# A change to a kernel

A Trainium2 kernel in raw Bass. Each change is traced through the code before it is run; then its result is given, and at the end why.

## The inputs

From the reference program:

~~~python
kernel_name = 'mk_seq_preln_d1_jaxref_r2_0b256b'
~~~

The reference program's inputs, by name, type and shape:

~~~text
L0_attn_x: float32 [8, 2048, 512]
L0_attn_A_log: float32 [512, 16]
L0_attn_D: float32 [512]
L0_attn_x_proj_w: float32 [96, 512]
L0_attn_dt_proj_w: float32 [512, 64]
L0_attn_dt_proj_b: float32 [512]
L0_ffn_weight_q: int8 [512, 512]
L0_ffn_weight_scale: float32 [512]
L0_ffn_bias: float32 [512]
~~~

## The kernel

This version passes the check below. Parts that the changes do not touch are left out, as marked.

~~~python
import concourse.bass as bass
from concourse import mybir
from contextlib import ExitStack
PERIOD = 1000
PLACES = {
        "act_b": (-254, -225, -223, -180, -180, -169, -139, -106, -105, -62, -29, 24, 33, 33, 72, 72, 108,
        108, 146, 157, 241, 241, 241, 241, 252, 361, 367, 382, 382, 385, 401, 518, 554, 554, 554, 555, 564,
        565, 582, 590, 675, 700),
        "add_b": (1370,),
        "add_c": (2141,),
        "aggr0": (-1134,),
        "amax": (1155,),
        "ascale": (1263,),
        "b_c": (-452,),
        "bc_out": (-478,),
        "bias_p": (20000, 20001, 20002, 20003),
        "carry": (32, 51, 110, 154, 208, 294, 329, 354, 528, 560, 594, 645, 663, 754, 829, 932),
        "centre": (1370, 1370, 1371, 1380),
        "d_t": (-442, -407, -375, -369),
        "decay": (-186, -185, -149, -113, -61, -58, -33, -7, -6, 30, 37, 37, 37, 37, 62, 62, 62, 109, 129,
        139, 142, 142, 142, 142, 180, 197, 197, 197, 222, 222, 222, 280, 280, 284, 299, 303, 347, 347, 414,
        470, 472, 509, 515, 515, 520, 530, 530, 537, 600, 633, 635, 635, 662, 662, 662, 662, 662, 662, 662,
# ... lines 23 to 79 left out
FIRST = {
# ... lines 81 to 152 left out
LAST = {
# ... lines 154 to 196 left out
def build(nc, cs, dg, b4, x, a_log, d_skip, wxp, wdt, dt_b, wq, ws, bias, out):
# ... lines 198 to 202 left out
    ALU = mybir.AluOpType
    ACT = mybir.ActivationFunctionType
    B, LB, D, NS = x.shape[0], 2048, 512, 16
    L = 512
    T = L // 128
    KB = D // 128
    NCH = B * LB // L
    CPB = LB // L
    END = NCH - 1
    MAGIC = 12582912.0
    NX = 4
    ROWS = {2: 4, 5: 4, 8: 4, 11: 4, 14: 4, 15: 2}
    DIAG = tuple(ROWS)
    SCALED = tuple(n for n in range(NS) if ROWS.get(n, 0) < T)
    BYACT = tuple((n, j) for n in SCALED for j in range(ROWS.get(n, 0), T))
    NPB = 3
    NXP = 1
    NXA = T - NXP
    NB, NDG = len(SCALED), len(DIAG)
    W = NDG * T * 128
    NA, ND, NG, NR = 7, 3, 2, 4
    xf = x.rearrange("b l d -> (b l) d")
    of = out.rearrange("b l d -> (b l) d")
    AX = mybir.AxisListType
    ctx = ExitStack()
    with ctx:
        def sb(name, shape, dt=fp32):
            return ctx.enter_context(nc.sbuf_tensor(name, shape, dt))
        def ps(name, shape, dt=fp32):
            return ctx.enter_context(nc.psum_tensor(name, shape, dt))
        def sem(name):
            return ctx.enter_context(nc.semaphore(name))
        X = [sb(f"X{i}", [128, T, D]) for i in range(NX)]
        XN = [sb(f"XN{i}", [128, T, D]) for i in range(2)]
        DEL = [sb(f"DEL{i}", [128, KB, L]) for i in range(2)]
        CB = sb("CB", [128, 4 * NG, L])
        XT = sb("XT", [128, KB, L])
        XP = sb("XP", [97, L])
        BC = [sb(f"BC{i}", [128, T, NS]) for i in range(2)]
        A = [sb(f"A{i}", [128, KB, L]) for i in range(NA)]
        DB = [sb(f"DB{i}", [128, T, D]) for i in range(ND)]
        DG = sb("DG", [128, NR, T, 128])
        CAR = sb("CAR", [128, NS, KB])
        C = sb("C", [128, T, D])
        QT = sb("QT", [128, T, KB, 128], bf16)
        ST = sb("ST", [128, T, 6])
        MV = sb("MV", [128, T, 2])
        SX = sb("SX", [128, 3, T])
        SM = sb("SM", [128, 4, T])
        PW = sb("PW", [128, 4, T])
        RO = sb("RO", [128, 4, T])
        AM = sb("AM", [128, 4, T])
        ones = sb("ones", [128, 128])
        eps = sb("eps", [128, 2])
        idf = sb("idf", [128, 128])
        wqb = sb("wqb", [128, KB, D], bf16)
        wxs = sb("wxs", [128, KB, 96])
        wds = sb("wds", [97, D])
        al = sb("al", [128, KB, NS])
        ae = sb("ae", [128, KB, NS])
        an = sb("an", [128, KB, NS])
        dd = sb("dd", [128, KB, 128])
        dks = sb("dks", [128, KB])
        wsb = sb("wsb", [128, D])
        bib = sb("bib", [128, D])
        one = sb("one", [1, 128], bf16)
        big = sb("big", [1, D], bf16)
        CQ = C[:, 0:T // 2, :].rearrange("p t d -> p (t d)").bitcast(int16)
        CT = C[:, T // 2:T, :].rearrange("p t d -> p (t d)").bitcast(int16).rearrange("p (b r) -> p b r", r=128)
        PB = [ps(f"PB{i}", [128, L]) for i in range(NPB)]
        Y = [ps(f"Y{i}", [128, D]) for i in range(T)]
        PM = ps("PM", [128, 512])
        s_w = sem("s_w")
        s_w2 = sem("s_w2")
        s_w3 = sem("s_w3")
        s_xl = [sem(f"s_xl{i}") for i in range(NX)]
        s_x0 = [sem(f"s_x0{j}") for j in range(T)]
        s_id = sem("s_id")
        s_one = sem("s_one")
        s_zero = sem("s_zero")
        s_zd = [sem(f"s_zd{i}") for i in range(2)]
        s_ae = sem("s_ae")
        s_an = sem("s_an")
        s_wb = sem("s_wb")
        s_db = sem("s_db")
        s_car = sem("s_car")
        s_mul = sem("s_mul")
        s_mg = sem("s_mg")
        s_cs = sem("s_cs")
        s_cb = [sem(f"s_cb{i}") for i in range(NG)]
        s_dgs = sem("s_dgs")
        s_dgl = [sem(f"s_dgl{i}") for i in range(NR)]
        s_dd = sem("s_dd")
        s_dy = sem("s_dy")
        s_y = sem("s_y")
        s_exp = sem("s_exp")
        s_tb = sem("s_tb")
        s_th = sem("s_th")
        s_scan = sem("s_scan")
        s_bn = sem("s_bn")
        s_ag = sem("s_ag")
        s_nm = sem("s_nm")
        s_sq = sem("s_sq")
        s_rs = sem("s_rs")
        s_sh = sem("s_sh")
        s_lv = sem("s_lv")
        s_st = sem("s_st")
        s_xn = sem("s_xn")
        s_xnp = sem("s_xnp")
        s_xt = sem("s_xt")
        s_xe = sem("s_xe")
        s_xd = sem("s_xd")
        s_xp = sem("s_xp")
        s_xpe = sem("s_xpe")
        s_bct = sem("s_bct")
        s_bce = sem("s_bce")
        s_dt = sem("s_dt")
        s_del = sem("s_del")
        s_dlt = sem("s_dlt")
        s_du = sem("s_du")
        s_c = sem("s_c")
        s_cl = sem("s_cl")
        s_am = sem("s_am")
        s_la = sem("s_la")
        s_ro = sem("s_ro")
        s_ir = sem("s_ir")
        s_qu = sem("s_qu")
        s_as = sem("s_as")
        s_k = sem("s_k")
        s_pv = sem("s_pv")
        s_z = sem("s_z")
        s_zm = sem("s_zm")
        s_ep = sem("s_ep")
        s_big = sem("s_big")
        s_qt = sem("s_qt")
        s_tr = sem("s_tr")
        s_qe = sem("s_qe")
        s_mm = sem("s_mm")
        s_o = sem("s_o")
        s_xb = sem("s_xb")
        s_fp = sem("s_fp")
        s_fv = sem("s_fv")
        s_end = sem("s_end")
        s_oa = sem("s_oa")
        s_op = sem("s_op")
        s_b4 = sem("s_b4")
        s_xo = [sem(f"s_xo{i}") for i in range(2)]
        s_ab = [sem(f"s_ab{i}") for i in range(2)]
        s_ac = [sem(f"s_ac{i}") for i in range(2)]
        block = ctx.enter_context(nc.Block())
        def bank(p, i):
            return PM if p else Y[i]
        def bank_q(p, j):
            return PM if p < END else Y[j]
        def place(name, i, p):
            if p == 0 and i < len(FIRST.get(name, ())):
                return FIRST[name][i]
            if p == END and name in LAST:
                return PERIOD * p + LAST[name][i]
            return PERIOD * p + PLACES[name][i]
        def run(**tasks):
            for _, name, i, p in sorted((place(name, i, p), name, i, p) for name in tasks
                                        for i in range(len(PLACES[name])) for p in range(NCH)):
                tasks[name](p, i)
        def car_done(s):
            full, k = divmod(s + 1, NS)
            return (full - full // CPB) * NS + (k if full % CPB != CPB - 1 else 0)
        def scaled(s):
            full, k = divmod(s + 1, NS)
            return full * NB + len([n for n in SCALED if n < k])
        def loaded(p):
            return 16 * (p // NX + (1 if p % NX else 0))
        def rows(p):
            return XN[(p + 1) % 2] if p == END else C
        def diag_unit(e):
            return NS * (e // NDG) + DIAG[e % NDG]
        def scaled_unit(m):
            return NS * (m // NB) + SCALED[m % NB]
        @block.sync
        def _(sp):
            def load(p):
                i = p % NX
                if p >= NX:
                    sp.wait_ge(s_xo[(p - NX) % 2], 16 * ((p - NX) // 2 + 1))
                    sp.wait_ge(s_c, T * (p - NX + 1))
                sp.dma_start(X[i][:, :, :], xf[p * L:(p + 1) * L, :].rearrange("(t p) d -> p t d", p=128))\
                  .then_inc(s_xl[i], 16)
            def later(p):
                if p >= 2:
                    load(p)
            def store_c(p):
                sp.wait_ge(s_xpe, p + 1)
                if p >= 2:
                    for q in range(4 * p - 4 - NG, 4 * p - 4):
                        sp.wait_ge(s_cb[q % NG], 16 * (q // NG + 1))
                sp.dma_start(cs[p % 2], XP[80:96, :]).then_inc(s_cs, 16)
            def load_c(p, q):
                sp.wait_ge(s_cs, 16 * (p + 1))
                i = 4 * p + q
                if i >= NG:
                    sp.wait_ge(s_mul, 4 * (i - NG) + 4)
                sp.dma_start(CB[:, 4 * (i % NG):4 * (i % NG) + 4, :],
                             cs[p % 2, 4 * q:4 * q + 4, :].partition_broadcast(128)).then_inc(s_cb[i % NG], 16)
            def store_g(p):
                sp.wait_ge(s_bce, p + 1)
                if p <= 1:
                    sp.wait_ge(s_zd[p], 16)
                if p >= 2:
                    for e in range(NDG * (p - 2), NDG * (p - 1)):
                        sp.wait_ge(s_dgl[e % NR], 16 * (e // NR + 1))
                diagonals = dg[p % 2, 0:128 * (W + 1)].rearrange("(p w) -> p w", w=W + 1)[:, 0:W]\
                    .rearrange("p (n j c) -> p n j c", n=NDG, c=128)
                for d, n in enumerate(DIAG):
                    sp.dma_start(diagonals[:, d, :, 0], BC[p % 2][:, :, n], allow_slow_non_contiguous=True)\
                      .then_inc(s_dgs, 16)
            def load_g(p, d):
                e = NDG * p + d
                sp.wait_ge(s_dgs, 16 * NDG * (p + 1))
                if e >= NR:
                    sp.wait_ge(s_tb, 4 * diag_unit(e - NR) + 4)
                elif e == NR - 1:
                    sp.wait_ge(s_zd[1], 16)
                sp.dma_start(DG[:, e % NR, :, :],
                             dg[p % 2, 0:128 * W].rearrange("(p n j c) -> p n j c", p=128, n=NDG, c=128)[:, d, :, :])\
                  .then_inc(s_dgl[e % NR], 16)
            def put_x(p):
                if p == END:
                    return
                sp.wait_ge(s_y, T * (p + 1))
                sp.dma_start(of[p * L:(p + 1) * L, :].rearrange("(t p) d -> p t d", p=128), X[p % NX][:, :, :])\
                  .then_inc(s_xo[p % 2], 16)
            def turn(p):
                if p == END:
                    return
                sp.wait_ge(s_c, T * (p + 1))
                sp.dma_start_transpose(CT, CQ).then_inc(s_tr, 16)
            def blank(i, r):
                sp.dma_start(dg[i, 0:128 * W].rearrange("(p n w) -> p n w", p=128, n=NDG),
                             DG[:, r, :, :].rearrange("p j c -> p (j c)").unsqueeze(1).broadcast_to([128, NDG, T * 128]))\
                  .then_inc(s_zd[i], 16)
# ... lines 443 to 452 left out
            def late(p, i):
                if p:
                    return
                if i == 1:
                    blank(1, NR - 1)
# ... lines 458 to 467 left out
            def put_last(p, j):
                if p == END:
                    sp.wait_ge(s_fp if j < 2 else s_fv, j % 2 + 1)
                    sp.dma_start(of[p * L + j * 128:p * L + (j + 1) * 128, :], rows(p)[:, j, :]).then_inc(s_end, 16)
            run(put_last=put_last, late=late, turn=lambda p, i: turn(p), load=lambda p, i: later(p), store_c=lambda p, i: store_c(p), load_c=load_c,
                store_g=lambda p, i: store_g(p), load_g=load_g, put_x=lambda p, i: put_x(p))
# ... lines 474 to 480 left out
        def _(gp):
# ... lines 482 to 493 left out
            gp.wait_ge(s_one, 1)
            gp.affine_select(out=idf[:, :], in_=ones[:, :], compare_op=ALU.is_equal, fill=0.0,
                             base=0, pattern=[[-1, 128]], channel_multiplier=1).then_inc(s_id, 1)
            def shift0(p):
                gp.wait_ge(s_rs, p + 1)
                if p >= 1:
                    gp.wait_ge(s_xn, NXA * p)
                gp.tensor_tensor(SM[:, 3, :], SM[:, 2, :], SM[:, 1, :], ALU.mult).then_inc(s_sh, 1)
            def xn_p(p, i):
                j = NXA + i
                if i == 0:
                    gp.wait_ge(s_sh, p + 1)
                    if p >= 2:
                        gp.wait_ge(s_tb, 4 * NS * (p - 1))
                gp.tensor_scalar(XN[p % 2][:, j, :], X[p % NX][:, j, :], SM[:, 2, j:j + 1], SM[:, 3, j:j + 1],
                                 ALU.mult, ALU.add).then_inc(s_xnp, 1)
                if p == 0 and i == NXP - 1:
                    skip()
            def skip():
                gp.wait_ge(s_ae, 1)
                gp.tensor_scalar(an[:, :, :], ae[:, :, :], -1.0, 1.0, ALU.mult, ALU.mult).then_inc(s_an, 1)
                gp.wait_ge(s_id, 1)
                gp.wait_ge(s_w, 80)
                for g in range(KB):
                    gp.tensor_scalar(dd[:, g, :], idf[:, :], dks[:, g:g + 1], 1.0, ALU.mult, ALU.mult).then_inc(s_dd, 1)
            def ascale(p):
                if p >= 1:
                    gp.wait_ge(s_st, p)
                gp.wait_ge(s_ir, p + 1)
                gp.tensor_tensor(PW[:, 3, :], PW[:, 1, :], RO[:, 3, :], ALU.mult).then_inc(s_qu, 1)
                gp.wait_ge(s_qu, p + 1)
                gp.tensor_tensor(RO[:, 1, :], PW[:, 3, :], RO[:, 2, :], ALU.add).then_inc(s_as, 1)
                gp.wait_ge(s_as, p + 1)
                gp.wait_ge(s_pv, p + 1)
                gp.tensor_tensor(AM[:, 0, :], RO[:, 0, :], RO[:, 1, :], ALU.mult).then_inc(s_z, 1)
                gp.wait_ge(s_z, p + 1)
                if p >= 1:
                    gp.wait_ge(s_oa, T * p)
                gp.tensor_scalar(AM[:, 1, :], AM[:, 0, :], 2e-6 * D, 1.0 / (254.0 * D), ALU.max, ALU.mult).then_inc(s_zm, 1)
            def step(p):
                if p == END:
                    gp.wait_ge(s_st, p)
                gp.wait_ge(s_k, p + 1)
                gp.tensor_tensor(AM[:, 3, :], AM[:, 2, :], RO[:, 0, :], ALU.mult).then_inc(s_st, 1)
            def times_c(k, n):
                s = NS * k + n
                if s == NS * NCH - 1:
                    gp.wait_ge(s_cb[s // 4 % NG], 16 * (s // 4 // NG + 1))
                    for g in range(KB):
                        gp.wait_ge(s_scan, 4 * s + g + 1)
                        gp.tensor_tensor(A[s % NA][:, g, :], A[s % NA][:, g, :], CB[:, s % (4 * NG), :],
                                         ALU.mult).then_inc(s_mg, 1)
                    return
                if k % CPB != CPB - 1:
                    gp.wait_ge(s_car, car_done(s))
                else:
                    gp.wait_ge(s_scan, 4 * (s + 1))
                gp.wait_ge(s_cb[s // 4 % NG], 16 * (s // 4 // NG + 1))
                gp.tensor_tensor(A[s % NA][:, :, :], A[s % NA][:, :, :],
                                 CB[:, s % (4 * NG), :].unsqueeze(1).broadcast_to([128, KB, L]), ALU.mult).then_inc(s_mul, 1)
            def centre(p, j):
                if p == END:
                    return
                if j == 0:
                    gp.wait_ge(s_st, p + 1)
                    gp.wait_ge(s_nm, p + 1)
                gp.tensor_scalar(CQ[:, j * D:(j + 1) * D], X[p % NX][:, j, :], SX[:, 1, j:j + 1], AM[:, 3, j:j + 1],
                                 ALU.add, ALU.mult).then_inc(s_c, 1)
            def scale_p(p):
                if p == END:
                    return
                gp.wait_ge(s_oa, T * (p + 1))
                gp.wait_ge(s_w3, 32)
                gp.tensor_tensor(C[:, :, :], C[:, :, :], wsb[:, :].unsqueeze(1).broadcast_to([128, T, D]), ALU.mult)\
                  .then_inc(s_op, 1)
            def add_b(p):
                if p == END:
                    return
                if p == 0:
                    gp.wait_ge(s_b4, 16)
                gp.wait_ge(s_xo[p % 2], 16 * (p // 2 + 1))
                gp.dma_start(of[p * L:(p + 1) * L, :].rearrange("(p t) d -> p (t d)", p=128),
                             b4.rearrange("t d -> (t d)").partition_broadcast(128), accum_op=ALU.add).then_inc(s_ab[p % 2], 16)
            def add_c(p):
                if p == END:
                    return
                gp.wait_ge(s_op, p + 1)
                gp.wait_ge(s_ab[p % 2], 16 * (p // 2 + 1))
                gp.dma_start(of[p * L:(p + 1) * L, :].rearrange("(t p) d -> p t d", p=128), C[:, :, :],
                             accum_op=ALU.add).then_inc(s_ac[p % 2], 16)
            def bias_p(p, j):
                if p == END:
                    gp.wait_ge(s_cl, T)
                    gp.wait_ge(s_w3, 32)
                    gp.tensor_tensor(X[p % NX][:, j, :], X[p % NX][:, j, :], bib[:, :], ALU.add).then_inc(s_xb, 1)
            def last_p(p, j):
                if p == END:
                    gp.wait_ge(s_o, j + 1)
                    gp.wait_ge(s_xb, j + 1)
                    gp.tensor_tensor(rows(p)[:, j, :], rows(p)[:, j, :], X[p % NX][:, j, :], ALU.add).then_inc(s_fp, 1)
            run(bias_p=bias_p, last_p=last_p, shift0=lambda p, i: shift0(p), xn_p=xn_p, ascale=lambda p, i: ascale(p), step=lambda p, i: step(p), centre=centre,
                times_c=times_c, scale_p=lambda p, i: scale_p(p), add_b=lambda p, i: add_b(p), add_c=lambda p, i: add_c(p))
        @block.scalar
        def _(act):
            act.preload_act_table_set("natural_log_exp_and_others")
            def decay(k, i):
                n, g = divmod(i, KB)
                s = NS * k + n
                if n == 0:
                    act.wait_ge(s_del, KB * k + g + 1)
                    if k == 0:
                        act.wait_ge(s_an, 1)
                if g == 0 and s >= NA:
                    act.wait_ge(s_th, 4 * (s - NA + 1))
                act.activation(A[s % NA][:, g, :], DEL[k % 2][:, g, :], ACT.Exp, scale=an[:, g, n:n + 1])\
                   .then_inc(s_exp, 1)
            def carry(k, n):
                s = NS * k + n
                if k % CPB != CPB - 1:
                    act.wait_ge(s_scan, 4 * (s + 1))
                    act.activation(CAR[:, n, :], A[s % NA][:, :, L - 1], ACT.Copy).then_inc(s_car, 1)
            def act_b(k, i):
                n, j = BYACT[i]
# ... lines 617 to 621 left out
                if j == ROWS.get(n, 0):
                    if m >= ND:
                        act.wait_ge(s_tb, 4 * scaled_unit(m - ND) + 4)
                i = act.activation(DB[m % ND][:, j, :], XN[k % 2][:, j, :], ACT.Copy, scale=BC[k % 2][:, j, n:n + 1])
                if j == T - 1:
                    i.then_inc(s_db, 1)
            def log0(p):
                act.wait_ge(s_ag, T * (p + 1))
                if p == 0:
                    act.wait_ge(s_one, 3)
                else:
                    act.wait_ge(s_sh, p)
                act.activation(SM[:, 0, :], MV[:, :, 1], ACT.Ln, bias=eps[:, 0:1]).then_inc(s_ep, 1)
                act.activation(SM[:, 1, :], MV[:, :, 0], ACT.Copy, scale=-1.0).then_inc(s_ep, 1)
            def rstd0(p):
                act.wait_ge(s_ep, 2 * p + 2)
                if p >= 1:
                    act.wait_ge(s_xn, NXA * p)
                    act.wait_ge(s_xnp, NXP * p)
                act.activation(SM[:, 2, :], SM[:, 0, :], ACT.Exp, scale=-0.5).then_inc(s_rs, 1)
            def square(p, j):
                act.wait_ge(s_y, T * p + j + 1)
                if j == 0:
                    act.wait_ge(s_wb, 2)
                    if p == END:
                        act.wait_ge(s_tb, 4 * NS * p)
                    elif p >= 1:
                        act.wait_ge(s_ac[(p - 1) % 2], 16 * ((p - 1) // 2 + 1))
                        act.wait_ge(s_pv, p)
                act.activation(rows(p)[:, j, :], X[p % NX][:, j, :], ACT.Square, bias=SX[:, 0, j:j + 1], scale=-float(D),
                               accum_out=SX[:, 2, j:j + 1]).then_inc(s_sq, 1)
            def var1(p):
                act.wait_ge(s_sq, T * (p + 1))
                if p >= 1:
                    act.wait_ge(s_c, T * p)
                    act.wait_ge(s_st, p)
                act.activation(PW[:, 0, :], SX[:, 2, :], ACT.Ln, bias=eps[:, 0:1], scale=1.0 / D ** 3).then_inc(s_lv, 1)
                act.activation(SX[:, 1, :], SX[:, 0, :], ACT.Copy, scale=-1.0 / D).then_inc(s_nm, 1)
                act.wait_ge(s_lv, p + 1)
                act.activation(RO[:, 0, :], PW[:, 0, :], ACT.Exp, scale=-0.5).then_inc(s_pv, 1)
            def root(p):
                act.wait_ge(s_am, p + (T if p == END else 1))
                if p >= 1:
                    act.wait_ge(s_as, p)
                act.activation(PW[:, 2, :], PW[:, 1, :], ACT.Ln, bias=eps[:, 1:2]).then_inc(s_la, 1)
                act.wait_ge(s_la, p + 1)
                act.activation(RO[:, 2, :], PW[:, 2, :], ACT.Exp, scale=0.5).then_inc(s_ro, 1)
            def xn(p, j):
                if j == 0:
                    act.wait_ge(s_sh, p + 1)
                    if p >= 2:
                        act.wait_ge(s_tb, 4 * NS * (p - 1))
                act.activation(XN[p % 2][:, j, :], X[p % NX][:, j, :], ACT.Identity, bias=SM[:, 3, j:j + 1],
                               scale=SM[:, 2, j:j + 1]).then_inc(s_xn, 1)
                if p == 0 and j == NXA - 1:
                    act.wait_ge(s_w, 80)
                    act.activation(ae[:, :, :], al[:, :, :], ACT.Exp).then_inc(s_ae, 1)
            def xt_out(p, g):
                n = KB * p + g
                if p > 0 or g % 2 == 0:
                    act.wait_ge(s_xt, n + 1)
                    if g == 0 and p >= 1:
                        act.wait_ge(s_dy, T * p)
                    act.activation(XT[:, g, :], bank(p, g)[:, :], ACT.Copy).then_inc(s_xe, 1)
                if p == 0 and g == KB - 1:
                    act.preload_act_table_set("softplus")
            def xp_out(p):
                act.wait_ge(s_xp, p + 1)
                if p >= 1:
                    act.wait_ge(s_dt, KB * p)
                    act.wait_ge(s_cs, 16 * p)
                act.activation(XP[0:96, :], PM[0:96, :], ACT.Copy).then_inc(s_xpe, 1)
            def bc_out(p):
                act.wait_ge(s_bct, p + 1)
                if p >= 2:
                    act.wait_ge(s_dgs, 16 * NDG * (p - 1))
                act.activation(BC[p % 2][:, :, :], PM[:, :].rearrange("p (t e) -> p t e", t=T)[:, :, 64:80],
                               ACT.Copy).then_inc(s_bce, 1)
            def delta(p, g):
                act.wait_ge(s_dt, KB * p + g + 1)
                if g == 0 and p >= 2:
                    act.wait_ge(s_exp, 4 * NS * (p - 1))
                    act.wait_ge(s_dlt, T * (p - 1))
                act.activation(DEL[p % 2][:, g, :], bank(p, g)[:, :], ACT.Softplus).then_inc(s_del, 1)
                if g == KB - 1:
                    act.preload_act_table_set("natural_log_exp_and_others")
            def scale_a(p, j):
                if p == END:
                    return
                act.wait_ge(s_mm, T * p + j + 1)
                act.wait_ge(s_k, p + 1)
                act.activation(C[:, j, :], bank_q(p, j)[:, :], ACT.Copy, scale=AM[:, 1, j:j + 1]).then_inc(s_oa, 1)
            def qt_out(p, j):
                if p == END:
                    act.wait_ge(s_qt, j + 1)
                    if j == 0:
                        act.wait_ge(s_mm, T * p)
                    act.activation(QT[:, j, :, :].rearrange("p k l -> p (k l)"), Y[j][:, :], ACT.Copy,
                                   bias=-MAGIC).then_inc(s_qe, 1)
                elif j == 0:
                    act.wait_ge(s_tr, 16 * (p + 1))
                    if p >= 1:
                        act.wait_ge(s_mm, T * p)
                    act.activation(QT[:, :, :, :].rearrange("p t k l -> p (t k l)"), CT.rearrange("p b r -> p (b r)"), ACT.Copy)\
                       .then_inc(s_qe, 1)
            run(xn=xn, square=square, log0=lambda p, i: log0(p), rstd0=lambda p, i: rstd0(p), var1=lambda p, i: var1(p), root=lambda p, i: root(p),
                xt_out=xt_out, delta=delta,
                xp_out=lambda p, i: xp_out(p), bc_out=lambda p, i: bc_out(p),
                qt_out=qt_out, scale_a=scale_a, decay=decay, act_b=act_b,
                carry=carry)
        @block.tensor
        def _(pe):
            pe.wait_ge(s_id, 1)
            for i in range(40):
                pe.transpose(PM[:, 0:128], idf[:, :], idf[:, :])
            def tb(k, i):
                n, g = divmod(i, KB)
                s = NS * k + n
                if g == 0:
                    if n in DIAG:
                        pe.wait_ge(s_du, T * (k + 1))
                        e = NDG * k + DIAG.index(n)
                        pe.wait_ge(s_dgl[e % NR], 16 * (e // NR + 1))
                    if n in SCALED:
                        pe.wait_ge(s_db, scaled(s))
                u = 4 * s + g
                if u >= NPB:
                    pe.wait_ge(s_scan, u - NPB + 1)
                for j in range(T):
                    if j < ROWS.get(n, 0):
                        i = pe.matmul(PB[u % NPB][:, j * 128:(j + 1) * 128], XN[k % 2][:, j, g * 128:(g + 1) * 128],
                                      DG[:, (NDG * k + DIAG.index(n)) % NR, j, :], start=True, stop=True)
                    else:
                        i = pe.transpose(PB[u % NPB][:, j * 128:(j + 1) * 128],
                                         DB[(scaled(s) - 1) % ND][:, j, g * 128:(g + 1) * 128], idf[:, :])
                i.then_inc(s_tb, 1)
            def th(k, i):
                n, j = divmod(i, T)
                s = NS * k + n
                if j == 0:
                    if s == NS * NCH - 1:
                        pe.wait_ge(s_mg, KB)
                    else:
                        pe.wait_ge(s_mul, s + 1)
                if n == 0:
                    if k >= 1:
                        pe.wait_ge(s_y, T * (k - 1) + j + 1)
                    else:
                        pe.wait_ge(s_dd, KB)
                    for g in range(KB):
                        i = pe.matmul(Y[j][:, g * 128:(g + 1) * 128], XT[:, g, j * 128:(j + 1) * 128], dd[:, g, :],
                                      start=(g == 0), stop=False, skip_group_check=True)
                    i.then_inc(s_dy, 1)
                for g in range(KB):
                    i = pe.matmul(Y[j][:, g * 128:(g + 1) * 128], A[s % NA][:, g, j * 128:(j + 1) * 128], idf[:, :],
                                  is_transpose=True, start=False, stop=(n == NS - 1), skip_group_check=True)
                i.then_inc(s_th, 1)
            def idle(p, i):
                if p == END:
                    if i == 0:
                        pe.wait_ge(s_y, T * NCH)
                        pe.wait_ge(s_oa, T * END)
                    elif i == 1:
                        pe.wait_ge(s_sq, T * NCH)
                    elif i == 2:
                        pe.wait_ge(s_as, NCH)
                    else:
                        pe.wait_ge(s_k, NCH)
                    for _ in range((16, 22, 12, 6)[i]):
                        pe.transpose(PM[:, 0:128], idf[:, :], idf[:, :])
            def warm(p, i):
                if p == 0:
                    if i == 0:
                        pe.wait_ge(s_bce, 1)
                    for _ in range(8):
                        pe.transpose(PM[:, 0:128], idf[:, :], idf[:, :])
            def x_t(p, g):
                if g == 0:
                    pe.wait_ge(s_xn, NXA * (p + 1))
                    pe.wait_ge(s_xnp, NXP * (p + 1))
                    if p >= 1:
                        pe.wait_ge(s_du, T * p)
                    if p >= 3:
                        pe.wait_ge(s_oa, T * (p - 2))
                elif p:
                    pe.wait_ge(s_xe, KB * p + g - 2)
                for j in range(T):
                    i = pe.transpose(bank(p, g)[:, j * 128:(j + 1) * 128], XN[p % 2][:, j, g * 128:(g + 1) * 128],
                                     idf[:, :])
                i.then_inc(s_xt, 1)
            def x_p(p, g):
                if p == 0:
                    pe.wait_ge(s_xd if g % 2 else s_xe, g // 2 + 1)
                    pe.wait_ge(s_w, 80)
                elif g == 0:
                    pe.wait_ge(s_xe, KB * (p + 1) - 2)
                i = pe.matmul(PM[0:96, :], wxs[:, g, :], XT[:, g, :], start=(g == 0), stop=(g == KB - 1))
                if g == KB - 1:
                    i.then_inc(s_xp, 1)
            def b_c(p):
                pe.wait_ge(s_xpe, p + 1)
                for j in range(T):
                    i = pe.transpose(PM[:, j * 128:j * 128 + 96], XP[0:96, j * 128:(j + 1) * 128], idf[0:96, 0:96])
                i.then_inc(s_bct, 1)
            def d_t(p, g):
                if g == 0:
                    if p == 0:
                        pe.wait_ge(s_xpe, 1)
                        pe.wait_ge(s_one, 5)
                    else:
                        pe.wait_ge(s_bce, p + 1)
                elif p:
                    pe.wait_ge(s_del, KB * p + g)
                pe.matmul(bank(p, g)[:, :], wds[:, g * 128:(g + 1) * 128], XP[:, :], start=True, stop=True)\
                  .then_inc(s_dt, 1)
            def dl_t(p, j):
                if j == 0:
                    pe.wait_ge(s_del, KB * (p + 1))
                elif p:
                    pe.wait_ge(s_du, T * p + j)
                for g in range(KB):
                    i = pe.transpose(bank(p, j)[:, g * 128:(g + 1) * 128], DEL[p % 2][:, g, j * 128:(j + 1) * 128],
                                     idf[:, :])
                i.then_inc(s_dlt, 1)
            def q_t(p, j):
                if p < END:
                    return
                pe.wait_ge(s_cl, j + 1)
                if j == 0:
                    pe.wait_ge(s_big, 2)
                    pe.wait_ge(s_du, T * NCH)
                    pe.wait_ge(s_oa, T * p)
                pe.matmul(Y[j][:, :], one[:, :], big[:, :], start=True, stop=False, skip_group_check=True)
                for g in range(KB):
                    i = pe.matmul(Y[j][:, g * 128:(g + 1) * 128], rows(p)[:, j, g * 128:(g + 1) * 128], idf[:, :],
                                  is_transpose=True, start=False, stop=(g == KB - 1), skip_group_check=True)
                i.then_inc(s_qt, 1)
            def q_mm(p, j):
                n = T * p + j
                if p == END:
                    pe.wait_ge(s_qe, p + j + 1)
                elif j == 0:
                    pe.wait_ge(s_qe, p + 1)
                    pe.wait_ge(s_du, T * min(p + 3, NCH))
                    if p >= 1:
                        pe.wait_ge(s_oa, T * p)
                else:
                    pe.wait_ge(s_oa, n)
                if n == 0:
                    pe.wait_ge(s_wb, 2)
                for g in range(KB):
                    i = pe.matmul(bank_q(p, j)[:, :], QT[:, j, g, :], wqb[:, g, :], start=(g == 0), stop=(g == KB - 1))
                i.then_inc(s_mm, 1)
            run(idle=idle, warm=warm, x_t=x_t, x_p=x_p, d_t=d_t, b_c=lambda p, i: b_c(p), dl_t=dl_t, q_t=q_t, q_mm=q_mm, tb=tb, th=th)
        @block.vector
        def _(dve):
            def weights(p, h):
                if p:
                    return
                dve.wait_ge(s_w2, 16 * (h + 1))
                low = C[:, :, :].rearrange("p t d -> p (t d)").bitcast(int32)\
                    .rearrange("p (k o two) -> p k o two", k=2, two=2)[:, :, :, 0]
                dve.tensor_copy(wqb[:, 2 * h:2 * h + 2, :], low).then_inc(s_wb, 1)
            def xt_d(p, i):
                if p == 0:
                    g = 2 * i + 1
                    dve.wait_ge(s_xt, g + 1)
                    dve.tensor_copy(XT[:, g, :], bank(p, g)[:, :]).then_inc(s_xd, 1)
            def scan(k, i):
                n, g = divmod(i, KB)
                s = NS * k + n
                dve.wait_ge(s_exp, 4 * s + g + 1)
                dve.wait_ge(s_tb, 4 * s + g + 1)
                init = 0.0
                if k % CPB:
                    if g == 0:
                        dve.wait_ge(s_car, car_done(s - NS))
                    init = CAR[:, n, g:g + 1]
                dve.tensor_tensor_scan(A[s % NA][:, g, :], A[s % NA][:, g, :], PB[(4 * s + g) % NPB][:, :], init,
                                       ALU.mult, ALU.add).then_inc(s_scan, 1)
            def gather(p, j):
                dve.wait_ge(s_th, 4 * NS * (p + 1) - 3 + j)
                if j == 0 and p >= 1:
                    dve.wait_ge(s_sq, T * p)
                    dve.wait_ge(s_nm, p)
                dve.scalar_tensor_tensor(X[p % NX][:, j, :], Y[j][:, :], 1.0, X[p % NX][:, j, :], ALU.mult, ALU.add,
                                         accum_out=SX[:, 0, j:j + 1]).then_inc(s_y, 1)
            def stats(p, j):
                n = T * p + j
                if p == 0:
                    dve.wait_ge(s_x0[j], 16)
                elif j == 0:
                    dve.wait_ge(s_xl[p % NX], loaded(p))
                    dve.wait_ge(s_ag, T * p)
                dve.bn_stats(ST[:, j, :], X[p % NX][:, j, :]).then_inc(s_bn, 1)
            def aggr(p):
                dve.wait_ge(s_bn, T * (p + 1))
                if p >= 1:
                    dve.wait_ge(s_ep, 2 * p)
                for i in range(T):
                    dve.bn_aggr(MV[:, i, :], ST[:, i, :]).then_inc(s_ag, 1)
            def du(p, j):
                n = T * p + j
                dve.wait_ge(s_dlt, n + 1)
                dve.tensor_tensor(XN[p % 2][:, j, :], bank(p, j)[:, :], XN[p % 2][:, j, :], ALU.mult).then_inc(s_du, 1)
            def amax(p):
                if p >= 1:
                    dve.wait_ge(s_as, p)
                if p == END:
                    for j in range(T):
                        dve.wait_ge(s_sq, T * p + j + 1)
                        dve.tensor_reduce(PW[:, 1, j:j + 1], rows(p)[:, j, :], AX.X, ALU.max).then_inc(s_am, 1)
                else:
                    dve.wait_ge(s_sq, T * (p + 1))
                    dve.tensor_reduce(PW[:, 1, :], C[:, :, :], AX.X, ALU.max).then_inc(s_am, 1)
            def inv(p):
                dve.wait_ge(s_ro, p + 1)
                if p >= 1:
                    dve.wait_ge(s_qu, p)
                dve.reciprocal(RO[:, 3, :], RO[:, 2, :]).then_inc(s_ir, 1)
            def scales(p):
                dve.wait_ge(s_zm, p + 1)
                if p >= 1:
                    dve.wait_ge(s_st, p)
                dve.reciprocal(AM[:, 2, :], AM[:, 1, :]).then_inc(s_k, 1)
            def last_q(p, j):
                if p == END:
                    dve.wait_ge(s_st, p + 1)
                    dve.wait_ge(s_nm, p + 1)
                    dve.tensor_scalar(rows(p)[:, j, :], X[p % NX][:, j, :], SX[:, 1, j:j + 1], AM[:, 3, j:j + 1],
                                      ALU.add, ALU.mult).then_inc(s_cl, 1)
            def scale_out(p, j):
                n = T * p + j
                if p < END:
                    return
                dve.wait_ge(s_mm, n + 1)
                dve.scalar_tensor_tensor(rows(p)[:, j, :], bank_q(p, j)[:, :], AM[:, 1, j:j + 1], wsb[:, :],
                                         ALU.mult, ALU.mult).then_inc(s_o, 1)
            def last_v(p, i):
                j = i + 2
                if p == END:
                    dve.wait_ge(s_o, j + 1)
                    dve.wait_ge(s_xb, j + 1)
                    dve.tensor_tensor(rows(p)[:, j, :], rows(p)[:, j, :], X[p % NX][:, j, :], ALU.add).then_inc(s_fv, 1)
            run(last_v=last_v, xt_d=xt_d, stats0=stats, aggr0=lambda p, i: aggr(p), gather=gather, du=du, amax=lambda p, i: amax(p),
                scale_out=scale_out, inv=lambda p, i: inv(p), scales=lambda p, i: scales(p),
                weights=weights, last_q=last_q, scan=scan)
_INS = ["x", "a_log", "d_skip", "wxp", "wdt", "dt_b", "wq", "ws", "bias"]
def kernel(L0_attn_x, L0_attn_A_log, L0_attn_D, L0_attn_x_proj_w, L0_attn_dt_proj_w, L0_attn_dt_proj_b,
           L0_ffn_weight_q, L0_ffn_weight_scale, L0_ffn_bias):
    import numpy as _np
    import concourse.bacc as _bacc
    from concourse import mybir as _mybir
    from concourse.bass_utils import run_bass_kernel_spmd as _run
    nc = _bacc.Bacc("TRN2", target_bir_lowering=False, num_devices=1)
    host = [L0_attn_x, L0_attn_A_log, _np.asarray(L0_attn_D).reshape(4, 128).T, _np.asarray(L0_attn_x_proj_w).T, _np.asarray(L0_attn_dt_proj_w).T,
            _np.asarray(L0_attn_dt_proj_b).reshape(1, 512), _np.asarray(L0_ffn_weight_q).T, L0_ffn_weight_scale, L0_ffn_bias]
    arrays, args = {}, []
    for name, a in zip(_INS, host):
        a = _np.ascontiguousarray(a)
        if a.dtype.kind in "iu":
            a = a.astype(_np.int64)
        arrays[f"in_{name}"] = a
        args.append(nc.dram_tensor(f"in_{name}", a.shape, _mybir.dt.from_np(a.dtype), kind="ExternalInput").ap())
    o = nc.dram_tensor("out_0", (8, 2048, 512), _mybir.dt.float32, kind="ExternalOutput").ap()
    cs = nc.dram_tensor("c_rows", (2, 16, 512), _mybir.dt.float32).ap()
    dg = nc.dram_tensor("b_diag", (2, 128 * 3073), _mybir.dt.float32).ap()
    b4 = nc.dram_tensor("bias_rows", (4, 512), _mybir.dt.float32).ap()
    build(nc, cs, dg, b4, *args, o)
    r = _run(nc, [arrays], core_ids=[0])
    return r.results[0]["out_0"]
~~~

## The check

Each version is built for the chip and then run in the instruction-level simulator with its race detector on. The run must end, and the outputs must be finite and agree with the reference within bounds. A version can fail by a data race, a semaphore race, a deadlock, NaN or inf, wrong values, a read of memory that it has not written, or a refusal by the build. The simulator fills memory that was never written with NaN and refuses most reads of bytes that still belong to an earlier tile.

## Change 1, to the kernel above

~~~diff
--- before.py
+++ after.py
@@ -270,7 +270,8 @@
         CQ = C[:, 0:T // 2, :].rearrange("p t d -> p (t d)").bitcast(int16)
         CT = C[:, T // 2:T, :].rearrange("p t d -> p (t d)").bitcast(int16).rearrange("p (b r) -> p b r", r=128)
         PB = [ps(f"PB{i}", [128, L]) for i in range(NPB)]
-        Y = [ps(f"Y{i}", [128, D]) for i in range(T)]
+        YR = ps("YR", [128, 2, T // 2, D])
+        Y = [YR[:, i // 2, i % 2, :] for i in range(T)]
         PM = ps("PM", [128, 512])
         s_w = sem("s_w")
         s_w2 = sem("s_w2")
@@ -758,6 +759,9 @@
             def th(k, i):
                 n, j = divmod(i, T)
                 s = NS * k + n
+                at = [[YR[:, r, j // 2, (j % 2) * 256 + g * 64:(j % 2) * 256 + g * 64 + 64] for r in range(2)]
+                      for g in range(KB)]
+                half = [slice(64 * r, 64 * r + 64) for r in range(2)]
                 if j == 0:
                     if s == NS * NCH - 1:
                         pe.wait_ge(s_mg, KB)
@@ -765,16 +769,18 @@
                         pe.wait_ge(s_mul, s + 1)
                 if n == 0:
                     if k >= 1:
-                        pe.wait_ge(s_y, T * (k - 1) + j + 1)
+                        pe.wait_ge(s_y, T * (k - 1) + 2 * (j // 2) + 2)
                     else:
                         pe.wait_ge(s_dd, KB)
                     for g in range(KB):
-                        i = pe.matmul(Y[j][:, g * 128:(g + 1) * 128], XT[:, g, j * 128:(j + 1) * 128], dd[:, g, :],
-                                      start=(g == 0), stop=False, skip_group_check=True)
+                        for r in range(2):
+                            i = pe.matmul(at[g][r], XT[half[r], g, j * 128:(j + 1) * 128], dd[half[r], g, half[r]],
+                                          start=(g == 0 and j % 2 == 0), stop=False, skip_group_check=True)
                     i.then_inc(s_dy, 1)
                 for g in range(KB):
-                    i = pe.matmul(Y[j][:, g * 128:(g + 1) * 128], A[s % NA][:, g, j * 128:(j + 1) * 128], idf[:, :],
-                                  is_transpose=True, start=False, stop=(n == NS - 1), skip_group_check=True)
+                    for r in range(2):
+                        i = pe.matmul(at[g][r], A[s % NA][half[r], g, j * 128:(j + 1) * 128], idf[half[r], half[r]],
+                                      is_transpose=True, start=False, stop=(n == NS - 1), skip_group_check=True)
                 i.then_inc(s_th, 1)
             def idle(p, i):
                 if p == END:
@@ -904,7 +910,9 @@
                 if j == 0 and p >= 1:
                     dve.wait_ge(s_sq, T * p)
                     dve.wait_ge(s_nm, p)
-                dve.scalar_tensor_tensor(X[p % NX][:, j, :], Y[j][:, :], 1.0, X[p % NX][:, j, :], ALU.mult, ALU.add,
+                rows_x = X[p % NX][:, j, :].rearrange("p (g r c) -> p g r c", g=KB, r=2)
+                sums = YR[:, :, j // 2, (j % 2) * 256:(j % 2) * 256 + 256].rearrange("p r (g c) -> p g r c", g=KB)
+                dve.scalar_tensor_tensor(rows_x, sums, 1.0, rows_x, ALU.mult, ALU.add,
                                          accum_out=SX[:, 0, j:j + 1]).then_inc(s_y, 1)
             def stats(p, j):
                 n = T * p + j
~~~

### Trace

1. The hunks, in order.
- Allocation: four tensors `Y0..Y3` become one `YR` of `[128, 2, 2, 512]` fp32, and `Y[i]` is the view `YR[:, i // 2, i % 2, :]`.
- `th`, first part: new tables `at[g][r]` and `half[r]`.
- `th`, second part: the `s_y` wait at `n == 0` changes, the skip matmul is split into two 64-row halves, and `start` becomes true only for `g == 0` and even `j`. The transposes are split the same way.
- `gather`: the X operand is viewed as (g, r, c) and the PSUM operand collects two banks. Its waits are untouched.

2. Space. `YR` takes 2*2*512*4 = 8192 bytes per partition, or four 2 KiB banks, the same as four `Y` tensors. With three `PB` banks and `PM` the total is eight. `Y[0]` is bank 0 of `YR`, `Y[1]` bank 1, `Y[2]` bank 2 and `Y[3]` bank 3. Every old use such as `Y[j][:, g * 128:(g + 1) * 128]` is a slice of one 512-column bank. This closes on 3 + 4 + 1 = 8.

3. Where `th` now writes. `at[g][r] = YR[:, r, j // 2, (j % 2) * 256 + g * 64: ...+64]`.
- j=0: r=0 goes to bank 0 columns 0..255, r=1 to bank 2 columns 0..255.
- j=1: bank 0 and bank 2, columns 256..511.
- j=2: bank 1 and bank 3, columns 0..255.
- j=3: bank 1 and bank 3, columns 256..511.
The last piece, g=3, j odd, ends at 256+192+64 = 512, so no output crosses a bank.

4. Do the split operands give the right numbers? `XT[half[r], g, j * 128:(j + 1) * 128]` has K=64, M=128, and `dd[half[r], g, half[r]]` is 64 by 64. `dd` is the identity scaled per partition, so the off-diagonal blocks dropped by the split are zero. The result is channel g*128 + 64r + c. The transpose uses `idf[half[r], half[r]]`, again a 64 by 64 identity, starting at the same partition as its data, 0 or 64. Both row starts are legal tile positions. The values agree.

5. Do two row tiles meet in one bank? For any j, r=0 writes bank 0 or 1 and r=1 writes bank 2 or 3. The PSUM page of the Trainium skill says that TensorE writes from different row tiles into one bank and quadrant at once raise a collision; here the index `r` selects disjoint bank pairs, so within `th` this closes.

6. Written bits. At n=0, j=0, g=0 both halves have `start=True`, clearing banks 0 and 2. Pieces g=1..3 find clear bits and overwrite, then the n=0 transposes accumulate. j=1 has no start: its columns 256..511 are still clear, so it overwrites first, then adds. A start at j=1 would have cleared the live bits of j=0, and the condition `j % 2 == 0` avoids that. j=2 starts banks 1 and 3, and j=3 follows as j=1 did. At n=7 and n=15 every write finds its bit set and adds. The sums are sound.

7. Overwrite by the next chunk. For k=1, j=0 the wait is `s_y >= 2`, so gathers 0 and 1 of chunk 0 have read banks 0 and 2. For j=1 it is also 2; for j=2 and j=3 it is 4. At k=31, j=0 it is 4*30+2 = 122. Every next-chunk write to a bank pair follows both gathers of that pair. Could the earlier wait on `gather(k-1, 1)` close a cycle? That turns on the order of `gather` and `th` in `PLACES`, partly left out. The original waited for the same gather one `th` later; no printed line shows a cycle.

8. The gather operands. `sums` is p, g, r, c with steps 64, 1024 and 1 elements; `rows_x` has the same shape over 512 contiguous columns. Element (g, r, c) of j=0 is `YR[:, r, 0, g*64+c]`, which is channel g*128+64r+c. One PSUM tensor input is used and the output is SBUF. The skill's advanced-details page allows a read over several PSUM banks in one instruction. Three free dimensions fit its 4-D operand layout; whether the builder caps this instruction lower is not shown. The accumulator output still sums 512 elements in the same channel order.

9. Does the gather's wait cover its banks at the end of a chunk? `dve.wait_ge(s_th, 4 * NS * (p + 1) - 3 + j)`: for p=0, j=0 this is 64-3 = 61. After n=0..14 the counter is 60, and `th(0, 60)` (n=15, j=0) makes it 61. So `gather(0,0)` may start when only j=0 of n=15 is done. The next `th` unit, n=15, j=1, has no wait of its own, because `s_mul` is waited only at j=0 and `s_y` only at n=0. It writes `at[g][r]` with j=1, in banks 0 and 2, columns 256..511.

10. Is anything ordering those two? `gather(0,0)` reads banks 0 and 2, columns 0..255, on all 128 partitions. The write by `th` j=1 increments `s_th` to 62, which only `gather(0,1)` awaits. TensorE waits on nothing that `gather(0,0)` increments until chunk 1. TensorE writing and VectorE reading one bank and one quadrant are therefore unordered, on disjoint columns. Before the change j=0 was in bank 0 and j=1 in bank 1, so the same wait sufficed.

11. The PSUM page states that such a pair collides even at disjoint columns, and that guards must be by bank and quadrant. The same pairing occurs for `gather(p,2)` at count 63 against `th` j=3 at count 64, in banks 1 and 3. `gather(p,1)` against `th` j=2 is on different banks and closes. The last chunk repeats the pattern: `gather(31,0)` waits 64*32-3 = 2045 while `th` j=1 brings 2046.

12. Remaining users. In chunk 0, `bank(0, i)` is a full bank `Y[i]`, and `du(0,2)` now shares bank 2 with `th(0,0)` and its pair. The chain to the first `th` is `s_mul`, `s_car`, `s_scan`, then `s_tb` after `s_db`. The `act_b` wait lines are left out, but the scan follows on the vector queue whatever du units come before it. In the last chunk `q_t` waits `s_cl`, and `last_q` waits `s_st`, which follows all squares and hence all gathers. The full-bank reads there are by `Y[j]` with `s_qt` and `s_mm` per j, on separate banks, and close.

13. Weighing. The values, the written bits, the allocation and the next-chunk overwrite hold. The broken point is the even gathers: `gather(p,0)` reads the two banks that `th(n=15, j=1)` still writes, with no semaphore between them, first met at the end of chunk 0. The bytes are disjoint, so only a check by bank reports it; if the detector compared bytes alone, the numbers would be right. The forecast is a PSUM bank conflict, counted as a data race.

Verdict before the run: it fails with a data race (chance of passing: 32 in 100).

### Result

The version was refused by the build.

~~~text
AssertionError: scalar_tensor_tensor: in0 lowers to [[2048, 128], [64, 4], [1024, 2], [1, 64]], which has 3 free dimensions of more than one element; the compiler back end takes at most two besides the partition dimension (contiguous dimensions merge: slice or rearrange the operand so that they do, or issue one scalar_tensor_tensor per outer index) (the compiler back end: "ScalarTensorTensor instruction requires 2D or 3D inputs")
  line 882, in build: @block.vector
  line 974, in _: run(last_v=last_v, xt_d=xt_d, stats0=stats, aggr0=lambda p, i: aggr(p), gather=gather, du=du, amax=lambda p, i: amax(p),
  line 367, in run: tasks[name](p, i)
  line 915, in gather: dve.scalar_tensor_tensor(rows_x, sums, 1.0, rows_x, ALU.mult, ALU.add,
~~~

## Trying a fix

The builder refuses in0 of scalar_tensor_tensor in `gather`. That operand is `sums`: the leading 2048 is the row of `YR`, and [64, 4], [1024, 2], [1, 64] are g, r and c. None of them merge, so three free dimensions remain where two are allowed. `rows_x` would merge to 512, but r jumps 1024 elements in PSUM. Step 8 left this limit open. One instruction cannot follow r across banks, and putting r outermost only moves the third dimension to X. Keeping the halves in separate banks can therefore be done with one instruction per r, each with its own accumulator column, then a semaphore-ordered add into `SX[:, 0, j]`. The pairing of steps 9 to 11 stands behind it: `gather` at 61 and 63 reads banks that `th` still writes, so its wait must become 62 and 64.

~~~diff
--- before.py
+++ after.py
@@ -248,5 +248,5 @@
         ST = sb("ST", [128, T, 6])
         MV = sb("MV", [128, T, 2])
-        SX = sb("SX", [128, 3, T])
+        SX = sb("SX", [128, 5, T])
         SM = sb("SM", [128, 4, T])
         PW = sb("PW", [128, 4, T])
@@ -297,4 +297,5 @@
         s_dy = sem("s_dy")
         s_y = sem("s_y")
+        s_yh = sem("s_yh")
         s_exp = sem("s_exp")
         s_tb = sem("s_tb")
@@ -907,12 +908,15 @@
                                        ALU.mult, ALU.add).then_inc(s_scan, 1)
             def gather(p, j):
-                dve.wait_ge(s_th, 4 * NS * (p + 1) - 3 + j)
+                dve.wait_ge(s_th, 4 * NS * (p + 1) - 2 + 2 * (j // 2))
                 if j == 0 and p >= 1:
                     dve.wait_ge(s_sq, T * p)
                     dve.wait_ge(s_nm, p)
                 rows_x = X[p % NX][:, j, :].rearrange("p (g r c) -> p g r c", g=KB, r=2)
-                sums = YR[:, :, j // 2, (j % 2) * 256:(j % 2) * 256 + 256].rearrange("p r (g c) -> p g r c", g=KB)
-                dve.scalar_tensor_tensor(rows_x, sums, 1.0, rows_x, ALU.mult, ALU.add,
-                                         accum_out=SX[:, 0, j:j + 1]).then_inc(s_y, 1)
+                for r in range(2):
+                    sums = YR[:, r, j // 2, (j % 2) * 256:(j % 2) * 256 + 256].rearrange("p (g c) -> p g c", g=KB)
+                    dve.scalar_tensor_tensor(rows_x[:, :, r, :], sums, 1.0, rows_x[:, :, r, :], ALU.mult, ALU.add,
+                                             accum_out=SX[:, 3 + r, j:j + 1]).then_inc(s_yh, 1)
+                dve.wait_ge(s_yh, 2 * (T * p + j + 1))
+                dve.tensor_tensor(SX[:, 0, j:j + 1], SX[:, 3, j:j + 1], SX[:, 4, j:j + 1], ALU.add).then_inc(s_y, 1)
             def stats(p, j):
                 n = T * p + j
~~~

Each X half has free dimensions 4 and 64, and each PSUM half is 256 contiguous elements, so the limit is kept. `s_y` now follows both halves, and the waits on `s_sq` and `s_nm` free the partial sums before reuse. `SX` grows by 32 bytes per partition; the printed tensors leave roughly 100. The main risk is a deadlock: even gathers wait for one later `th` unit, and `PLACES` is partly left out. The three `PB` banks give some slack. Chance of passing: 72 in 100.

The patched version passed the check.

The run confirms that each operand now keeps within the limit and that the order deadlocks nowhere in the simulator; it was not run on a chip. The changed `s_th` wait was not tested alone. That it "must become 62 and 64" rests on the trace: no run showed the collision, and the order of the `gather`, `scan`, `tb` and `th` units, which could order the pair by another path, is partly left out. "One instruction cannot follow r across banks" holds only while `X` keeps its channel order g, r, c. The patch cures the refusal and gives up the single `gather` instruction and the even gathers' overlap with the next `th` unit.

## Why change 1 failed

The limit that decides the case comes from the message and is applied when the instruction is built, after contiguous dimensions merge. Before the change nothing came near it: `Y[j][:, :]` was 512 contiguous columns of one bank and `X[p % NX][:, j, :]` was contiguous too, so each operand merged to one free dimension.

On a chip. The build refuses this version, so no program exists and nothing reaches a chip.

The trace in hindsight. Step 8 went wrong. It derived the pattern and then wrote "Three free dimensions fit its 4-D operand layout; whether the builder caps this instruction lower is not shown". A general layout and the permission to read several banks were taken as enough for this instruction. Step 13 then weighed only events of a run, and this fault precedes any run.

Steps 9 to 11 point to a second fault. Their counts are right, but whether the pair is really unordered also depends on the partly left-out order of the units: a `scan` ahead of `gather(0,0)` could wait for a `tb` issued after `th` j=1. The refusal came first, and no run tested it. The patched version orders the pair by its own wait: `- 2 + 2 * (j // 2)` makes the wait of `gather(0,0)` 62 and that of `gather(0,2)` 64.

Step 12 closes `du` against the first `th` by the vector queue without establishing which comes first there; `PLACES` is only partly printed.

To carry over. When an operand of `scalar_tensor_tensor` is sliced or rearranged, in SBUF or PSUM, write its [step, count] list, drop dimensions of one element, merge what is contiguous, and check that at most two free dimensions remain. When one read spans two PSUM banks, recount its wait against the last TensorE write to either bank.
